# A change to a kernel

A Trainium2 kernel in raw Bass. Each change is traced through the code before it is run; then its result is given, and at the end why.

## The inputs

The reference program's inputs, by name, type and shape:

~~~text
x: float32 [100000, 16]
src: int32 [50000]
dst: int32 [50000]
edge_attr_2: float32 [50000, 2]
edge_attr_8: float32 [50000, 8]
edge_weight: float32 [50000]
node_vec1: float32 [100000, 1]
L0_gnn_weight: float32 [16]
L0_gnn_self_loop_weight: float32 []
L1_gnn_weight: float32 [4, 4, 16, 16]
L2_gnn_ln_g_n: float32 [16]
L2_gnn_ln_b_n: float32 [16]
L2_gnn_We_n: float32 [8, 128]
L2_gnn_be_n: float32 [128]
L2_gnn_Wr_n: float32 [16, 8]
L2_gnn_b_n: float32 [8]
L2_gnn_ln_g_r: float32 [16]
L2_gnn_ln_b_r: float32 [16]
L2_gnn_We_r: float32 [8, 128]
L2_gnn_be_r: float32 [128]
L2_gnn_Wr_r: float32 [16, 8]
L2_gnn_b_r: float32 [8]
L3_gnn_W_msg_tp: float32 [16, 8, 16]
L3_gnn_W_msg_lin: float32 [16, 16]
L3_gnn_W_upd_tp: float32 [16, 16, 16]
L3_gnn_W_upd_lin: float32 [16, 16]
~~~

## The kernel

This version passes the check below. Parts that the changes do not touch are left out, as marked.

~~~python
import concourse.bass as bass
from concourse import mybir
from contextlib import ExitStack
P = 128
N, E, D = 100000, 50000, 16
COLS = 784
NPAD = P * COLS
BC = 16
NB = COLS // BC
BW = BC * D
ROWS = 3
JB = 17
NBS = ROWS * JB
JW = JB * 28
CH = 112
NCH = COLS // CH
CW = CH * D
PER = CH // BC
FULL = N // COLS
LAST = N - FULL * COLS
WIDE = FULL // 16 * 16
ET = E // P
REST = E - ET * P
EC = 392
VS, GS = 14, 28
NAT = ET + 1
T = 440
G = 8
GROUPS = T // G
RING = 4
FD, FS = 21, 13
D_EW, D_SRC, D_LO, D_HI, D_REV, D_FWD = 0, 1, 2, 3, 4, 12
S_FWD, S_UV, S_DST, S_LO, S_HI = 0, 8, 10, 11, 12
T2 = 8
A9 = T2 + 1
HALF = 8
ZW = T
BLANKS = 20
EPS = 1e-5
class Steps:
    def __init__(self, eng, sem):
        self.eng, self.sem, self.k = eng, sem, 0
    def did(self, instruction):
        self.k += 1
        instruction.then_inc(self.sem, 1)
    def settle(self):
        self.eng.wait_ge(self.sem, self.k)
def build_gnn(nc, x_in, src_in, dst_in, attr2_in, attr8_in, attr8_rev_in, ew_in, w0_in, slw_in, w1_in,
# ... lines 49 to 52 left out
    ALU, ACT, AX = mybir.AluOpType, mybir.ActivationFunctionType, mybir.AxisListType
    NORM_MSG = float((D * T2) ** -0.5)
    NORM_UPD = float((D * D) ** -0.5)
    NORM_LIN = float(D ** -0.5)
    ctx = ExitStack()
    with ctx:
        def sb(name, shape, dt=f32):
            return ctx.enter_context(nc.sbuf_tensor(name, shape, dt))
        def sem(name):
            return ctx.enter_context(nc.semaphore(name))
        table = nc.dram_tensor("table", (NPAD, D), f32)
        rec_by = [nc.dram_tensor("edges_by_dst", (P * T, FD), f32),
                  nc.dram_tensor("edges_by_src", (P * T, FS), f32)]
        scan = [nc.dram_tensor(f"scan{s}", (P, T * BW), f32) for s in range(2)]
        scan_by_column = nc.dram_tensor("scan_by_column", (P, T * BW), f32)
# ... lines 68 to 70 left out
        natS = sb("natS", [P, NAT * FS])
        work = sb("work", [P, 9216])
        ident = sb("ident", [P, P])
# ... lines 74 to 83 left out
        small = sb("small", [P, 5 * CH])
        at_hi = [sb(f"at_hi{p}", [P, G * BC]) for p in range(2)]
        hats = [sb(f"hats{p}", [P, G * 8]) for p in range(2)]
        rowmask = sb("rowmask", [P, 8])
        eps = sb("eps", [P, 1])
# ... lines 89 to 102 left out
        def stage(words, dt=f32):
            nonlocal at
            at += words
            ap = x[:, at - words:at]
            return ap.bitcast(dt) if dt != f32 else ap
# ... lines 108 to 111 left out
        OH = h[:, 0:NBS * EC // 2].bitcast(bf16).rearrange("p (j u) -> p j u", j=NBS)
        JG = NBS * GS
# ... lines 114 to 130 left out
        sq = [work[:, (1 + i) * CW:(2 + i) * CW] for i in range(2)]
        nat_at = 0
        def late(words):
            nonlocal nat_at
            nat_at += words
            return natD[:, nat_at - words:nat_at]
# ... lines 137 to 143 left out
        basis = late(G * D)
        prod = late(2048)
        rootT = late(4 * P)
        rootH = late(2 * P)
        W4 = W1
        uA = prod[:, 0:CW]
        assert nat_at <= NAT * FD, nat_at
        sq2 = work[:, 3 * CW:4 * CW]
        small2 = natS[:, 4096:4096 + 4 * CH]
        outer, outerT = prod[:, 1024:1536], prod[:, 1536:2048]
        wide = [natS[:, i * 1024:(i + 1) * 1024] for i in range(4)]
        def sums_at(c, j):
            if c % 2:
                return work[:, 2048 + j * BW:2048 + (j + 1) * BW]
            o = 2048 + j * BW if j < 4 else nat_at - (PER - j) * BW
            return natD[:, o:o + BW]
        siluT, tC = work[:, 4096:4096 + CW], work[:, 4096 + CW:4096 + 2 * CW]
        tD = work[:, 0:CW]
        halves = [prod[:, i * 512:(i + 1) * 512] for i in range(4)]
        in_natS = [natS[:, i * 2048:(i + 1) * 2048] for i in range(2)]
        accs = [[prod, work[:, 6144:8192]], in_natS, in_natS, [work[:, 7168:9216], in_natS[1]]]
        psK = ctx.enter_context(nc.psum_tensor("psK", [P, 2048], f32))
        psX = ctx.enter_context(nc.psum_tensor("psX", [P, 2048], f32))
        psT = psX[:, 0:512]
        psP = [psX[:, 512:1024], psX[:, 1024:1536]]
        psR = psX[:, 1536:2048]
        product_at = psP + [psK[:, 0:512], psK[:, 512:1024]]
        raw = [psR[:, 256 + i * P:256 + (i + 1) * P] for i in range(2)]
        psQ = [psX[:, 0:1024], psX[:, 1024:2048]]
        pre = [ps[:, :].rearrange("p (b c) -> p b c", c=512)[:, 0:ROWS, 0:JW] for ps in (psX, psK)]
        mixb = psK[:, 0:CW]
        means = [psX[:, i * CH:(i + 1) * CH] for i in range(2)]
        sdevs = [psX[:, 512 + i * 512:512 + i * 512 + CH] for i in range(2)]
        masks = sem("masks")
        blanks = sem("blanks")
        cleared = sem("cleared")
        ids_in = sem("ids_in")
        attrs_in = sem("attrs_in")
        small_in = sem("small_in")
        weights = sem("weights")
        x_in_sem = sem("x_in")
        unstaged = sem("unstaged")
# ... lines 186 to 195 left out
        late_in = sem("late_in")
        w4_psum = sem("w4_psum")
        w4_ready = sem("w4_ready")
        stored = sem("stored")
        dve_step = sem("dve_step")
        names = ("taken", "outer", "bandT", "bandS", "prod", "used", "preact", "silu", "hats", "hatsraw",
                 "abs", "lo", "spread", "summed", "run")
        lacks = [("outer", "bandT", "bandS", "prod", "used", "preact", "silu", "hats", "hatsraw"),
                 ("taken", "preact", "silu"),
                 ("taken", "outer", "preact", "silu", "hats", "hatsraw"),
                 ("taken", "outer", "hats", "hatsraw")]
        ed = [{n: sem(f"e{l}_{n}") for n in names if n not in lacks[l]} for l in range(4)]
        gath = [sem(f"gath{k}") for k in range(RING)]
        rec_in = [sem(f"rec{k}") for k in range(RING)]
        run_out = [sem(f"out{p}") for p in range(2)]
        nnames = ("load0", "load1", "scaled", "mixed", "relu", "took", "center", "square", "varsum", "sdev", "norm",
                  "floor", "center2", "square2", "varsum2", "store")
        lacks = [("load0", "load1", "scaled", "mixed", "relu", "took", "floor", "center2", "square2", "varsum2"),
                 ("floor", "center2", "square2", "varsum2"), ("scaled", "mixed", "varsum"),
                 ("scaled", "mixed", "relu", "floor", "center2", "square2", "varsum2")]
        nd = [{n: sem(f"n{l}_{n}") for n in nnames if n not in lacks[l]} for l in range(4)]
        unames = ("load0", "load1", "filled", "emptied", "prod", "used", "half", "preact", "silu", "resid", "done")
        up = {n: sem(f"u_{n}") for n in unames}
        root_s = {n: sem(f"r_{n}") for n in ("rows", "rowsS", "sums", "added")}
        def v3(ap, f=D):
            return ap.rearrange("p (u f) -> p u f", f=f)
        def node_rows(t):
            return t.ap().rearrange("(p c) f -> p (c f)", p=P)
        def slots(s):
            return rec_by[s].ap().rearrange("(p t) f -> p (t f)", p=P)
        def at_chunk(t, c):
            return t[:, c * CW:(c + 1) * CW]
        FIELDS = [FD, FS]
        ORDER = [0, 1, 0, 1]
        LO, HI, ROW = [D_LO, S_LO], [D_HI, S_HI], [D_SRC, S_DST]
        def field(l, k, f, n=1):
            F = FIELDS[ORDER[l]]
            return v3(rec[k][:, 0:G * F], F)[:, :, f:f + n]
        def turns(g, n):
            return g // n + 1
        def past(l, k, n):
            return l * ((GROUPS - k + n - 1) // n)
        def fetched(l, g):
            return 16 * (past(l, g % RING, RING) + turns(g, RING))
        def gathered(l, g):
            return 16 * G * (past(l, g % RING, RING) + turns(g, RING))
        def kept_runs(l, g):
            return 16 * (past(l, g % 2, 2) + turns(g, 2))
        MASKS = 12
        CLEARED = 12
        IDS = 16 * 4
        ATTRS = 16 * 8
        SMALL = 16 * 2
        WEIGHTS = 16 * (2 + 8 * 13)
        LATE = 16 * 9
        NATIVE = 16 * NAT
        def last_run(c):
            return max(GROUPS - 2, (T - 1 - (NB - PER * (c + 1))) // G)
        def landed_run(c):
            return (T - 1 - (NB - PER * (c + 1))) // G
        TWOS = COLS // 8 - GROUPS
        def root_block(g):
            return (2 * g, 2) if g < TWOS else (g + TWOS, 1)
        QUADS = CH // 4
        DEEP = 4
        LAG = DEEP - 1
        PARTS = [(0, 4), (4, 3), (7, 4), (11, 3)]
        def bank_S(c, j):
            return 8 * c + j
        def bank_U(c, j):
            return 8 * c + 4 + j
        def products(q):
            return (wide[q % DEEP].rearrange("p (u k i) -> p u k i", k=D, i=D),
                    halves[q % DEEP].rearrange("p (u k i) -> p u k i", k=D, i=D // 2))
        block = ctx.enter_context(nc.Block())
        @block.sync
        def _(sp):
            def load(o, i, signal):
                sp.dma_start(o, i).then_inc(signal, 16)
            sp.wait_ge(cleared, CLEARED)
            with nc.allow_non_contiguous_dma(reason="the last column of edges and small weights"):
# ... lines 277 to 284 left out
                def empty(s):
                    w = BLANKS * FIELDS[s]
                    sp.dma_start(slots(s).rearrange("p (k w) -> p k w", w=w),
                                 blank[s][:, None, :].to_broadcast([P, T // BLANKS, w]))\
                        .then_inc(zeroed[s], 16)
# ... lines 290 to 316 left out
                for l in range(4):
                    s, e = ORDER[l], ed[l]
                    F = FIELDS[s]
                    def fetch(g):
                        sp.dma_start(rec[g % RING][:, 0:G * F], slots(s)[:, g * (G * F):(g + 1) * (G * F)])\
                            .then_inc(rec_in[g % RING], 16)
                    def keep_run(g):
                        sp.wait_ge(e["run"], G * g + G)
                        to = scan_by_column if l == 3 else scan[l % 2]
                        sp.dma_start(to.ap()[:, g * (G * BW):(g + 1) * (G * BW)], accs[l][g % 2])\
                            .then_inc(run_out[g % 2], 16)
# ... lines 328 to 341 left out
                    def runs_out(g):
                        for q in (g - 1, g):
                            sp.wait_ge(run_out[q % 2], kept_runs(l, q))
                    def last_tiles(c):
                        return [sp.value_load(last[s][0:1, bass.ds(j + c * PER, 1)], min_val=0, max_val=T - 1)
                                for j in range(PER)]
# ... lines 348 to 382 left out
        def _(pool):
            pool.memset(ident[:, :], 0.0).then_inc(masks, 1)
            pool.memset(lower[:, :], 1.0).then_inc(masks, 1)
            pool.memset(rowmask[:, :], 1.0).then_inc(masks, 1)
            pool.memset(padmask[:, :], 1.0).then_inc(masks, 1)
            pool.memset(allones[:, :], 1.0).then_inc(masks, 1)
            pool.iota(iota1[:, :], pattern=[[1, P]], base=1, channel_multiplier=0,
                      allow_small_or_imprecise_dtypes=True).then_inc(masks, 1)
            pool.iota(iotaT, pattern=[[1, T]], base=0, channel_multiplier=0,
                      allow_small_or_imprecise_dtypes=True).then_inc(masks, 1)
            for s in range(2):
                pool.memset(blank[s], 0.0).then_inc(blanks, 1)
# ... lines 395 to 410 left out
            def place(s):
                F, nat = FIELDS[s], (natD, natS)[s]
                pool.wait_ge(zeroed[s], 16)
                pool.wait_ge(copied, 6)
                for v in range(VS):
                    pool.wait_ge(places[s], v + 1)
                    for u in range(v * GS, min(v * GS + GS, NAT)):
                        n = REST if u == ET else P
                        pool.indirect_dma_start(
                            out=rec_by[s].ap(), out_offset=bass.IndirectOffsetOnAxis(ap=pos[s][0:n, u:u + 1], axis=0),
                            in_=nat[0:n, u * F:(u + 1) * F], in_offset=None).then_inc(placed[s], 16)
            place(0)
            for l in range(4):
                e = ed[l]
                used = e[("taken", "outer", "bandT", "bandT")[l]]
                F, f = FIELDS[ORDER[l]], ROW[ORDER[l]]
                pool.wait_ge(nd[l]["store"], 16 * NCH)
                for g in range(GROUPS):
                    k = g % RING
# ... lines 430 to 440 left out
            def finish(c):
                xs = x[:, bass.ds(c * CW, CW)]
                pool.wait_ge(up["emptied"], bank_U(c, 3) + 1)
                if c == 0:
                    pool.wait_ge(up["resid"], 1)
                nc.gpsimd.tensor_tensor(xs, xs, tC, ALU.add).then_inc(up["done"], 1)
            def update(c, first):
                for q in range(QUADS):
                    if q == 17 and not first:
                        finish(c - 1)
                    w, hf = products(q)
                    pool.wait_ge(up["used"], c * QUADS + (q + 1))
                    nc.gpsimd.tensor_tensor(hf, w[:, :, :, 0:8], w[:, :, :, 8:16], ALU.add).then_inc(up["half"], 1)
# ... lines 454 to 457 left out
        def _(pe):
            pe.wait_ge(masks, MASKS)
            def count(s):
                if s:
                    pe.wait_ge(kept, 1)
                for w, ps in ((allones, psX), (lower, psK)):
                    for b in range(ROWS):
                        if w is allones:
                            pe.wait_ge(in_block, ROWS * s + (b + 1))
                        for v in range(VS):
                            k = nc.tensor.matmul(v3(ps[:, b * 512:b * 512 + JW], GS), w[:, :],
                                                 OH[:, b * JB:(b + 1) * JB, v * GS:(v + 1) * GS],
                                                 start=v == 0, stop=v == VS - 1)
                    k.then_inc(counted, 1)
                pe.wait_ge(places[s], VS)
                nc.tensor.transpose(psK[:, 0:P], first128, ident[:, :]).then_inc(firstT, 1)
                pe.wait_ge(hits, s + 1)
                nc.tensor.matmul(psK[:, 512:512 + T], onesf, hitT, start=True, stop=True).then_inc(firstT, 1)
            count(0)
            count(1)
            pe.wait_ge(kept, 2)
            for l in range(4):
                e = ed[l]
                if l == 1:
                    pe.wait_ge(expanded, 1)
                if l == 2:
                    parts = [(s, 64 * q, 64, W2[s][:, q * 288:(q + 1) * 288]) for s in range(2) for q in range(2)]
                elif l == 3:
                    parts = [(0, 64 * m, 64, W3[:, m * 512:(m + 1) * 512]) for m in range(2)]
                else:
                    parts = []
# ... lines 489 to 503 left out
                def sums(q, half):
                    if half == 0:
                        pe.wait_ge(e["spread"], q + 1)
                        pe.wait_ge(e["lo"], q + 1)
                    if q:
                        pe.wait_ge(e["run"], q * G + (4 * half + 4 - G))
                    sums_of(q, range(4 * half, 4 * half + 4))
                def late_product(g, m):
                    s, row, high, w = parts[m]
                    if g == 1:
                        pe.wait_ge(e["used"], m + 1)
                    elif g > 1:
                        pe.wait_ge(e["run"], (g - 2) * G + 2 * (m - 1))
                    nc.tensor.matmul(psK[:, (m - 2) * 512:(m - 2) * 512 + w.shape[1]],
                                     featT[row:row + high, s * P:(s + 1) * P], w[row:row + high, :],
                                     start=True, stop=True).then_inc(e["prod"], 1)
                def upper_sums(g):
                    pe.wait_ge(e["spread"], g)
                    pe.wait_ge(e["lo"], g)
                    if g > 1:
                        pe.wait_ge(e["run"], (g - 1) * G)
                    sums_of(g - 1, range(4, 8))
                def lower_sums(g):
                    for b in range(2):
                        pe.wait_ge(e["used"], g * n + 3 + b)
                        sums_of(g - 1, (2 * b, 2 * b + 1))
                def product(g, m):
                    s, row, high, w = parts[m]
                    if g:
                        pe.wait_ge(e["used"], (g - 1) * n + (m + 1))
                    nc.tensor.matmul(psP[m % 2][:, 0:w.shape[1]], featT[row:row + high, s * P:(s + 1) * P],
                                     w[row:row + high, :],
                                     start=True, stop=True).then_inc(e["prod"], 1)
                def root_rows(g):
                    pe.wait_ge(root_s["rows"], g + 1)
                    for b in range(root_block(g)[1]):
                        nc.tensor.transpose(psT[:, 256 + b * P:256 + (b + 1) * P], rootH[:, b * P:(b + 1) * P],
                                            ident[:, :])
                def root_products(g):
                    pe.wait_ge(root_s["rowsS"], g + 1)
                    if g:
                        pe.wait_ge(root_s["added"], g)
                    for b in range(root_block(g)[1]):
                        for s in range(2):
                            kk = nc.tensor.matmul(psR[:, b * P:(b + 1) * P],
                                                  rootT[:, (2 * s + b) * P:(2 * s + b + 1) * P],
                                                  Wroot[s], start=s == 0, stop=s == 1)
                    kk.then_inc(root_s["sums"], 1)
                def outer_products(g):
                    pe.wait_ge(e["outer"], g + 1)
                    for m in range(4):
                        a = nc.tensor.transpose(psT[:, m * P:(m + 1) * P], outer[:, m * P:(m + 1) * P], ident[:, :])
                    a.then_inc(e["bandT"], 1)
                    pe.wait_ge(e["bandS"], g + 1)
                    if g:
                        pe.wait_ge(e["used"], g)
                    for m in range(4):
                        a = nc.tensor.matmul(psP[0][:, m * P:(m + 1) * P], outerT[:, m * P:(m + 1) * P], W1[:, 0:P],
                                             start=True, stop=True)
                    a.then_inc(e["prod"], 1)
# ... lines 564 to 579 left out
                        root_products(g)
                        if g:
                            upper_sums(g)
                            lower_sums(g)
                    elif g:
                        for half in range(2):
                            sums(g - 1, half)
                sums(GROUPS - 1, 0)
                sums(GROUPS - 1, 1)
                if l == 1:
                    pe.wait_ge(late_in, LATE)
                    nc.tensor.matmul(psR[:, 0:256], mlinT[0:D, :], upd[0:D, :], start=True, stop=True)\
                        .then_inc(w4_psum, 1)
                    pe.wait_ge(w4_ready, 1)
            def next_bank(n):
                if n >= 4:
                    pe.wait_ge(up["emptied"], n - 3)
                return (n % 4) * 512
            def silu_rows(c, j):
                pe.wait_ge(up["silu"], 2 * c + (1 + j // 2))
                o = next_bank(bank_S(c, j))
                b0, nb = PARTS[j]
                for b in range(nb):
                    k = nc.tensor.transpose(psK[:, o + b * P:o + (b + 1) * P], tC[:, (b0 + b) * P:(b0 + b + 1) * P],
                                            ident[:, :])
                k.then_inc(up["filled"], 1)
            def step_update(c, j):
                o = next_bank(bank_U(c, j))
                b0, nb = PARTS[j]
                for b in range(nb):
                    k = nc.tensor.matmul(psK[:, o + b * P:o + (b + 1) * P],
                                         siluT[:, (b0 + b) * P:(b0 + b + 1) * P], Wfin, start=True, stop=True)
                k.then_inc(up["filled"], 1)
# ... lines 613 to 637 left out
        def _(act):
            S = nc.scalar
            act.wait_ge(attrs_in, ATTRS)
            nd_, ns_ = v3(natD[:, :], FD), v3(natS[:, :], FS)
            S.activation(nd_[:, :, D_REV:D_REV + T2], v3(r8_s, T2)[:, 0:NAT, :], ACT.Copy).then_inc(copied, 1)
            S.activation(nd_[:, :, D_FWD + 1:D_FWD + A9], v3(a8_s, T2)[:, 0:NAT, :], ACT.Copy).then_inc(copied, 1)
            S.activation(nd_[:, :, D_EW], ew_s[:, 0:NAT], ACT.Copy).then_inc(copied, 1)
            S.activation(ns_[:, :, S_FWD:S_FWD + T2], v3(a8_s, T2)[:, 0:NAT, :], ACT.Copy).then_inc(copied, 1)
            S.activation(ns_[:, :, S_UV:S_UV + 2], v3(a2_s, 2)[:, 0:NAT, :], ACT.Copy).then_inc(copied, 1)
            var = small[:, CH:2 * CH]
            total2, sdev2 = small2[:, 2 * CH:3 * CH], small2[:, 3 * CH:4 * CH]
            def square(n, c, which=""):
                act.wait_ge(n["center" + which], c + 1)
                S.activation(sq2 if which else sq[c % 2], at_chunk(h, c), ACT.Square).then_inc(n["square" + which], 1)
            def root(n, c):
                act.wait_ge(n["varsum"], c + 1)
                S.activation(sdevs[c % 2], var, ACT.Sqrt, bias=eps[:, :], scale=1.0 / D).then_inc(n["sdev"], 1)
            def store(n, c):
                act.wait_ge(n["norm"], c + 1)
                act.dma_start(at_chunk(node_rows(table), c), at_chunk(h, c)).then_inc(n["store"], 16)
            def nodes(l):
                n = nd[l]
                def scaled(c):
                    if c:
                        act.wait_ge(n["took"], c)
                    S.activation(mixb, at_chunk(h, c), ACT.Copy, scale=slw1[:, :]).then_inc(n["scaled"], 1)
                def relu(c):
                    act.wait_ge(n["mixed"], c + 1)
                    S.activation(mixb, mixb, ACT.Relu).then_inc(n["relu"], 1)
                def odd_sums(c):
                    for q in (last_run(c) - 1, last_run(c)):
                        act.wait_ge(run_out[q % 2], kept_runs(0, q))
                    if c >= 2:
                        act.wait_ge(n["mixed"], c - 1)
                    for j in range(0, PER):
                        t = act.value_load(last[0][0:1, bass.ds(j + c * PER, 1)], min_val=0, max_val=T - 1)
                        act.dma_start(tin[1][:, bass.ds(j * BW, BW)], scan[0].ap()[:, bass.ds(t * BW, BW)])\
                            .then_inc(n["load1"], 16)
                if l == 2:
                    def root2(c):
                        act.wait_ge(n["varsum2"], c + 1)
                        S.activation(sdev2, total2, ACT.Sqrt).then_inc(n["sdev"], 1)
                    for c in range(NCH + 2):
                        if c >= 2:
                            root2(c - 2)
                        if c < NCH:
                            square(n, c)
                            if c:
                                act.wait_ge(n["center2"], c)
                            S.activation(uA, at_chunk(h, c), ACT.Relu).then_inc(n["relu"], 1)
                        if 1 <= c <= NCH:
                            square(n, c - 1, "2")
                        if c >= 2:
                            store(n, c - 2)
                    return
                if l == 1:
                    act.wait_ge(ed[0]["run"], GROUPS * G)
                    scaled(0)
                    act.wait_ge(ed[0]["summed"], GROUPS * 2)
                    odd_sums(1)
                for c in range(NCH + 1):
                    if l == 1 and c < NCH:
                        relu(c)
                        if c % 2 and c + 2 < NCH:
# ... lines 702 to 710 left out
            def edges(l):
                e = ed[l]
                def hat_factors(g):
                    k = g % RING
                    act.wait_ge(rec_in[k], fetched(l, g))
                    hv = hats[g % 2][:, :].rearrange("p (u c n) -> p u c n", c=2, n=4)
                    for m in range(4):
                        a = S.activation(hv[:, :, :, m], field(l, k, S_UV, 2), ACT.Abs, scale=1.5,
                                         bias=hatb[:, m:m + 1])
                    a.then_inc(e["hatsraw"], 1)
                    act.wait_ge(e["hatsraw"], g + 1)
                    S.activation(hats[g % 2][:, :], hats[g % 2][:, :], ACT.Relu, scale=-1.0, bias=one[:, :])\
                        .then_inc(e["hats"], 1)
                def partition_of(g):
                    to = at_lo[g % 2]
                    act.wait_ge(rec_in[g % RING], fetched(l, g))
                    if g >= 2:
                        act.wait_ge(e["summed"], (g - 1) * 2)
                    for t in range(G):
                        a = S.activation(to[:, t * P:(t + 1) * P], iota1[:, :], ACT.Abs,
                                         bias=field(l, g % RING, LO[ORDER[l]])[:, t, :])
                    a.then_inc(e["abs"], 1)
                    act.wait_ge(e["abs"], g + 1)
                    S.activation(to, to, ACT.Relu, scale=-1.0, bias=one[:, :]).then_inc(e["lo"], 1)
                def root_rows(g):
                    o, nb = root_block(g)
                    S.activation(rootH[:, 0:nb * P], h[:, o * P:(o + nb) * P], ACT.Copy).then_inc(root_s["rows"], 1)
                def features(g):
                    act.wait_ge(e["bandT"], g + 1)
                    if l == 1:
                        S.activation(outerT, psT, ACT.Copy).then_inc(e["bandS"], 1)
                        return
                    ps = psT[:, (g % 2) * P:(g % 2 + 1) * P]
# ... lines 744 to 762 left out
                for g in range(GROUPS):
# ... lines 764 to 768 left out
                    if l == 3:
                        act.wait_ge(e["preact"], g + 1)
                        S.activation(raw[g % 2], basis, ACT.Silu, scale=NORM_MSG).then_inc(e["silu"], 1)
            def expand():
                act.wait_ge(weights, WEIGHTS)
# ... lines 774 to 796 left out
            HW = CW // 2
            def emptied(n, out, j, scale=1.0):
                act.wait_ge(up["filled"], n + 1)
                b0, nb = PARTS[j]
                o = (n % 4) * 512
                return S.activation(out[:, b0 * P:(b0 + nb) * P], psK[:, o:o + nb * P], ACT.Copy, scale=scale)\
                    .then_inc(up["emptied"], 1)
            def silu(c, half):
                act.wait_ge(up["preact"], 2 * c + (half + 1))
                S.activation(tC[:, half * HW:(half + 1) * HW], tD[:, half * HW:(half + 1) * HW], ACT.Silu,
                             scale=NORM_UPD).then_inc(up["silu"], 1)
            def move(c, j):
                emptied(bank_S(c, j), siluT, j)
            def take_update(c, j):
                emptied(bank_U(c, j), tC, j, NORM_LIN)
            def store_out(c):
                for a, b in ((0, WIDE), (WIDE, FULL)):
                    act.dma_start(out[a * COLS:b * COLS, :].rearrange("(p c) f -> p (c f)", c=COLS)
                                  [:, bass.ds(c * CW, CW)], x[a:b, bass.ds(c * CW, CW)]).then_inc(stored, 16)
# ... lines 816 to 845 left out
        def _(dve):
            V = nc.vector
            own = Steps(dve, dve_step)
            def clear(t, value=0.0):
                V.memset(t, value).then_inc(cleared, 1)
# ... lines 851 to 866 left out
            def bc(ap, f=D):
                return ap[:, :, None].to_broadcast([P, ap.shape[1], f])
# ... lines 869 to 888 left out
            def sort(s):
# ... lines 890 to 900 left out
                A, B, C, I = tiny
# ... lines 902 to 904 left out
                def b4(t):
                    return t.rearrange("p (b j) -> p b j", b=ROWS)
# ... lines 907 to 934 left out
                for v in range(VS):
# ... lines 936 to 945 left out
                    V.scalar_tensor_tensor(pos[s][:, v * GS:(v + 1) * GS], posi[1], float(T), posi[2],
                                           ALU.mult, ALU.add).then_inc(places[s], 1)
                    if v < VS - 1:
                        own.did(V.tensor_tensor(nxt, hit, now, ALU.add))
# ... lines 950 to 955 left out
                dve.wait_ge(firstT, 2 * s + 2)
                V.tensor_scalar(keep[s][:, :], psK[:, 512:512 + T], -1.0, 1.0, ALU.mult, ALU.add).then_inc(kept, 1)
            var = small[:, CH:2 * CH]
            mean2, floor2, total2, sdev2 = [small2[:, i * CH:(i + 1) * CH] for i in range(4)]
            def load_wait(n, c):
                dve.wait_ge(n[f"load{c % 2}"], 16 * PER * (c // 2 + 1))
            def mean_of(t, m):
                own.did(V.tensor_reduce(m, v3(t), AX.X, ALU.add))
            def center(t, m, c, done):
                V.scalar_tensor_tensor(v3(at_chunk(h, c)), bc(m), -1.0 / D, v3(t), ALU.mult, ALU.add).then_inc(done, 1)
            def nodes(l):
                n = nd[l]
                if l == 2:
                    return nodes_twice(n)
                def mix(c):
                    load_wait(n, c)
                    dve.wait_ge(n["scaled"], c + 1)
                    V.tensor_tensor(mixb, mixb, tin[c % 2], ALU.add).then_inc(n["mixed"], 1)
                if l == 0:
                    dve.wait_ge(x_in_sem, 16 * 4)
                for c in range(NCH + 1):
                    if c < NCH:
                        xs = at_chunk(x, c)
                        if l == 1:
                            mix(c)
                            dve.wait_ge(n["relu"], c + 1)
                            V.scalar_tensor_tensor(xs, mixb, 1.0, xs, ALU.min, ALU.add)\
                                .then_inc(n["took"], 1)
                            dve.wait_ge(n["took"], c + 1)
                        if l == 3:
                            load_wait(n, c)
                            V.tensor_tensor(xs, xs, tin[c % 2], ALU.add).then_inc(n["took"], 1)
                            dve.wait_ge(n["took"], c + 1)
                        mean_of(xs, means[c % 2])
                    if c:
                        dve.wait_ge(n["square"], c)
                        V.tensor_reduce(var, v3(sq[(c - 1) % 2]), AX.X, ALU.add).then_inc(n["varsum"], 1)
                    if c < NCH:
                        own.settle()
                        center(xs, means[c % 2], c, n["center"])
                    if c:
                        sdev, hs = sdevs[(c - 1) % 2], at_chunk(h, c - 1)
                        dve.wait_ge(n["sdev"], c)
                        own.did(V.reciprocal(sdev, sdev))
                        own.settle()
                        V.scalar_tensor_tensor(v3(hs), v3(hs), 0.0, bc(sdev), ALU.max, ALU.mult).then_inc(n["norm"], 1)
            def nodes_twice(n):
                for c in range(NCH + 2):
                    if c < NCH:
                        xs = at_chunk(x, c)
                        load_wait(n, c)
                        V.tensor_tensor(xs, xs, tin[c % 2], ALU.add).then_inc(n["took"], 1)
                        dve.wait_ge(n["took"], c + 1)
                        mean_of(xs, means[c % 2])
                    if c >= 2:
                        dve.wait_ge(n["square2"], c - 1)
                        own.did(V.tensor_reduce(var, v3(sq2), AX.X, ALU.add))
                    if c < NCH or c >= 2:
                        own.settle()
                    if c >= 2:
                        V.scalar_tensor_tensor(total2, var, 1.0 / D, floor2, ALU.mult, ALU.add)\
                            .then_inc(n["varsum2"], 1)
                    if c < NCH:
                        center(xs, means[c % 2], c, n["center"])
                    if 1 <= c <= NCH:
                        dve.wait_ge(n["square"], c)
                        if c >= 2:
                            dve.wait_ge(n["varsum2"], c - 1)
                        own.did(V.tensor_reduce(var, v3(sq[(c - 1) % 2]), AX.X, ALU.add))
                        dve.wait_ge(n["relu"], c)
                        own.did(V.tensor_reduce(mean2, v3(uA), AX.X, ALU.add))
                        own.settle()
                        V.tensor_scalar(floor2, var, EPS / D, EPS * EPS, ALU.mult, ALU.add).then_inc(n["floor"], 1)
                        dve.wait_ge(n["floor"], c)
                        center(uA, mean2, c - 1, n["center2"])
                    if c >= 2:
                        hs = at_chunk(h, c - 2)
                        dve.wait_ge(n["sdev"], c - 1)
                        own.did(V.reciprocal(sdev2, sdev2))
                        own.settle()
                        V.tensor_tensor(v3(hs), v3(hs), bc(sdev2), ALU.mult).then_inc(n["norm"], 1)
            def edges(l):
                s, e = ORDER[l], ed[l]
                acc = accs[l]
                def columns(g):
                    dve.wait_ge(rec_in[g % RING], fetched(l, g))
                    own.did(V.tensor_tensor(v3(at_hi[g % 2][:, :], BC), iota16[:, None, :].to_broadcast([P, G, BC]),
                                            field(l, g % RING, HI[s]).to_broadcast([P, G, BC]), ALU.is_equal))
                def spread_out(g):
                    par = g % 2
                    V.tensor_tensor(spread[par].rearrange("p (u c f) -> p u c f", c=BC, f=D),
                                    v3(at_hi[par][:, :], BC)[:, :, :, None].to_broadcast([P, G, BC, D]),
                                    v3(raw[par])[:, :, None, :].to_broadcast([P, G, BC, D]), ALU.mult)\
                        .then_inc(e["spread"], 1)
                def run(q):
                    par = q % 2
                    for t in range(G):
# ... lines 1053 to 1062 left out
                        V.scalar_tensor_tensor(acc[par][:, t * BW:(t + 1) * BW], was,
                                               keep[s][:, q * G + t:q * G + t + 1], psK[:, t * BW:(t + 1) * BW],
                                               ALU.mult, ALU.add).then_inc(e["run"], 1)
                def hat_of(k, coordinate):
                    return hats[k % 2][:, :].rearrange("p (u c n) -> p u c n", c=2, n=4)[:, :, coordinate, :]
                def outer_rows(g):
                    k = g % RING
                    dve.wait_ge(e["hats"], g + 1)
                    dve.wait_ge(gath[k], gathered(l, g))
                    V.tensor_tensor(outer.rearrange("p (u b i) -> p u b i", b=4, i=D),
                                    v3(rows[k][:, :])[:, :, None, :].to_broadcast([P, G, 4, D]),
                                    hat_of(k, 1)[:, :, :, None].to_broadcast([P, G, 4, D]), ALU.mult)\
                        .then_inc(e["outer"], 1)
                def messages(g):
                    k, par = g % RING, g % 2
                    if l == 0:
                        dve.wait_ge(gath[k], gathered(l, g))
                        V.tensor_tensor(v3(raw[par]), v3(rows[k][:, :]),
                                        field(l, k, D_EW).to_broadcast([P, G, D]), ALU.mult).then_inc(e["taken"], 1)
                        columns(g)
                        dve.wait_ge(e["taken"], g + 1)
# ... lines 1084 to 1097 left out
                    elif l == 2:
                        columns(g)
                        for m in range(4):
# ... lines 1101 to 1103 left out
                            V.tensor_tensor(prod[:, m * 288:(m + 1) * 288]
                                            .rearrange("p (u o t) -> p u o t", o=HALF, t=A9),
                                            product_at[m][:, 0:288].rearrange("p (u o t) -> p u o t", o=HALF, t=A9),
                                            at.to_broadcast([P, 4, HALF, A9]), ALU.mult).then_inc(e["used"], 1)
                        dve.wait_ge(e["used"], g * 4 + 4)
                        dve.wait_ge(root_s["sums"], g + 1)
# ... lines 1110 to 1113 left out
                    else:
                        columns(g)
                        for m in range(2):
                            dve.wait_ge(e["prod"], g * 2 + (m + 1))
                            V.tensor_tensor(prod[:, m * 512:(m + 1) * 512].rearrange("p (u h j) -> p u h j", h=D, j=T2),
                                            psP[m % 2].rearrange("p (u h j) -> p u h j", h=D, j=T2),
                                            field(l, k, S_FWD, T2)[:, 4 * m:4 * m + 4, None, :]
                                            .to_broadcast([P, 4, D, T2]), ALU.mult).then_inc(e["used"], 1)
                        dve.wait_ge(e["used"], g * 2 + 2)
                        V.tensor_reduce(v3(basis), prod[:, 0:1024].rearrange("p (u h j) -> p u h j", h=D, j=T2),
                                        AX.X, ALU.add).then_inc(e["preact"], 1)
                def root(g):
                    o, nb = root_block(g)
                    xs = x[:, o * P:(o + nb) * P]
                    dve.wait_ge(root_s["sums"], g + 1)
                    V.tensor_tensor(xs, xs, psR[:, 0:nb * P], ALU.add).then_inc(root_s["added"], 1)
                    dve.wait_ge(root_s["added"], g + 1)
                    V.tensor_tensor(v3(xs), v3(xs), bias16[:, None, :].to_broadcast([P, nb * 8, D]), ALU.add)
# ... lines 1132 to 1137 left out
                def residual(g):
                    o, nb = root_block(g)
                    xs, hs = [t[:, o * P:(o + nb) * P] for t in (x, h)]
                    k = V.tensor_tensor(xs, xs, hs, ALU.add)
                    if g == GROUPS - 1:
                        k.then_inc(up["resid"], 1)
# ... lines 1144 to 1179 left out
            def halved(c, q):
                dve.wait_ge(up["half"], c * QUADS + (q + 1))
                k = V.tensor_reduce(v3(tD[:, 64 * q:64 * q + 64]), products(q)[1], AX.X, ALU.add)
                if (q + 1) % (QUADS // 2) == 0:
                    k.then_inc(up["preact"], 1)
# ... lines 1185 to 1212 left out
_INS = ["x", "src", "dst", "edge_attr_2", "edge_attr_8", "edge_attr_8_reversed", "edge_weight", "L0_gnn_weight",
# ... lines 1214 to 1217 left out
def kernel(**inputs):
# ... lines 1219 to 1225 left out
    for name in _INS:
# ... lines 1227 to 1229 left out
        args.append(nc.dram_tensor(f"in_{name}_dram", a.shape, _mybir.dt.from_np(a.dtype), kind="ExternalInput").ap())
    out = nc.dram_tensor("out_0_dram", (N, D), _mybir.dt.float32, kind="ExternalOutput").ap()
# ... lines 1232 to 1235 left out
~~~

## The check

Each version is built for the chip and then run in the instruction-level simulator with its race detector on. The run must end, and the outputs must be finite and agree with the reference within bounds. A version can fail by a data race, a semaphore race, a deadlock, NaN or inf, wrong values, a read of memory that it has not written, or a refusal by the build. The simulator fills memory that was never written with NaN and refuses most reads of bytes that still belong to an earlier tile.

## Change 1, to the kernel above

~~~diff
--- before.py
+++ after.py
@@ -150,6 +150,8 @@
         assert nat_at <= NAT * FD, nat_at
         sq2 = work[:, 3 * CW:4 * CW]
         small2 = natS[:, 4096:4096 + 4 * CH]
+        centering = natS[:, 4096 + 4 * CH:4096 + 4 * CH + P]
+        eps2 = natS[:, 4096 + 4 * CH + P:4096 + 4 * CH + P + 1]
         outer, outerT = prod[:, 1024:1536], prod[:, 1536:2048]
         wide = [natS[:, i * 1024:(i + 1) * 1024] for i in range(4)]
         def sums_at(c, j):
@@ -173,6 +175,8 @@
         pre = [ps[:, :].rearrange("p (b c) -> p b c", c=512)[:, 0:ROWS, 0:JW] for ps in (psX, psK)]
         mixb = psK[:, 0:CW]
         means = [psX[:, i * CH:(i + 1) * CH] for i in range(2)]
+        psV = psX[:, 1536:1536 + CH]
+        CENTERED = [(psX[:, 0:1536], 0, 1536), (psK[:, 1792:2048], 1536, CW)]
         sdevs = [psX[:, 512 + i * 512:512 + i * 512 + CH] for i in range(2)]
         masks = sem("masks")
         blanks = sem("blanks")
@@ -209,10 +213,10 @@
         rec_in = [sem(f"rec{k}") for k in range(RING)]
         run_out = [sem(f"out{p}") for p in range(2)]
         nnames = ("load0", "load1", "scaled", "mixed", "relu", "took", "center", "square", "varsum", "sdev", "norm",
-                  "floor", "center2", "square2", "varsum2", "store")
-        lacks = [("load0", "load1", "scaled", "mixed", "relu", "took", "floor", "center2", "square2", "varsum2"),
-                 ("floor", "center2", "square2", "varsum2"), ("scaled", "mixed", "varsum"),
-                 ("scaled", "mixed", "relu", "floor", "center2", "square2", "varsum2")]
+                  "turned", "center2", "square2", "moved", "varsum2", "store")
+        lacks = [("load0", "load1", "scaled", "mixed", "relu", "took", "turned", "center2", "square2", "moved", "varsum2"),
+                 ("turned", "center2", "square2", "moved", "varsum2"), ("scaled", "mixed"),
+                 ("scaled", "mixed", "relu", "center2", "square2", "moved", "varsum2")]
         nd = [{n: sem(f"n{l}_{n}") for n in nnames if n not in lacks[l]} for l in range(4)]
         unames = ("load0", "load1", "filled", "emptied", "prod", "used", "half", "preact", "silu", "resid", "done")
         up = {n: sem(f"u_{n}") for n in unames}
@@ -476,6 +480,34 @@
             count(0)
             count(1)
             pe.wait_ge(kept, 2)
+            def node_sums(l):
+                n = nd[l]
+                for c in range(NCH):
+                    pe.wait_ge(n["center"], c + 1)
+                    if c:
+                        pe.wait_ge(n["square"], c)
+                    for b in range(CW // P):
+                        if l == 2 and c and b == 12:
+                            pe.wait_ge(n["square2"], c)
+                            pe.wait_ge(n["moved"], c)
+                        k = nc.tensor.transpose(psK[:, b * P:(b + 1) * P],
+                                                h[:, c * CW + b * P:c * CW + (b + 1) * P], ident[:, :])
+                    k.then_inc(n["turned"], 1)
+                    if l == 2:
+                        pe.wait_ge(n["relu"], c + 1)
+                        for b in range(CW // P):
+                            if b == 12:
+                                pe.wait_ge(n["square"], c + 1)
+                            to = psX[:, b * P:(b + 1) * P] if b < 12 else psK[:, (b + 2) * P:(b + 3) * P]
+                            k = nc.tensor.matmul(to, uA[:, b * P:(b + 1) * P], centering, start=True, stop=True)
+                        k.then_inc(n["center2"], 1)
+                    pe.wait_ge(n["square"], c + 1)
+                    if c:
+                        pe.wait_ge(n["varsum2"] if l == 2 else n["sdev"], c)
+                    for b in range(CW // P):
+                        k = nc.tensor.matmul(psV[:, b * 8:(b + 1) * 8], sq[0][:, b * P:(b + 1) * P],
+                                             rowmask[:, :], start=True, stop=True)
+                    k.then_inc(n["varsum"], 1)
             for l in range(4):
                 e = ed[l]
                 if l == 1:
@@ -586,7 +618,10 @@
                             sums(g - 1, half)
                 sums(GROUPS - 1, 0)
                 sums(GROUPS - 1, 1)
+                if l == 1 or l == 2:
+                    node_sums(l + 1)
                 if l == 1:
+                    pe.wait_ge(nd[2]["moved"], NCH)
                     pe.wait_ge(late_in, LATE)
                     nc.tensor.matmul(psR[:, 0:256], mlinT[0:D, :], upd[0:D, :], start=True, stop=True)\
                         .then_inc(w4_psum, 1)
@@ -673,22 +708,48 @@
                         t = act.value_load(last[0][0:1, bass.ds(j + c * PER, 1)], min_val=0, max_val=T - 1)
                         act.dma_start(tin[1][:, bass.ds(j * BW, BW)], scan[0].ap()[:, bass.ds(t * BW, BW)])\
                             .then_inc(n["load1"], 16)
+                def square_turned(c):
+                    if c:
+                        act.wait_ge(n["varsum"], c)
+                    S.activation(sq[0], psK[:, 0:CW], ACT.Square).then_inc(n["square"], 1)
                 if l == 2:
                     def root2(c):
                         act.wait_ge(n["varsum2"], c + 1)
-                        S.activation(sdev2, total2, ACT.Sqrt).then_inc(n["sdev"], 1)
+                        S.activation(sdev2, total2, ACT.Sqrt, bias=eps2, scale=1.0 / D).then_inc(n["sdev"], 1)
                     for c in range(NCH + 2):
-                        if c >= 2:
-                            root2(c - 2)
                         if c < NCH:
-                            square(n, c)
+                            act.wait_ge(n["turned"], c + 1)
                             if c:
                                 act.wait_ge(n["center2"], c)
-                            S.activation(uA, at_chunk(h, c), ACT.Relu).then_inc(n["relu"], 1)
-                        if 1 <= c <= NCH:
-                            square(n, c - 1, "2")
+                            S.activation(uA, psK[:, 0:CW], ACT.Relu).then_inc(n["relu"], 1)
                         if c >= 2:
                             store(n, c - 2)
+                        if c < NCH:
+                            square_turned(c)
+                        if 1 <= c <= NCH:
+                            root2(c - 1)
+                        if c < NCH:
+                            act.wait_ge(n["center2"], c + 1)
+                            if c:
+                                act.wait_ge(n["varsum2"], c)
+                            for ps, a, b in CENTERED:
+                                k = S.activation(sq2[:, a:b], ps, ACT.Square)
+                            k.then_inc(n["square2"], 1)
+                            for ps, a, b in CENTERED:
+                                k = S.activation(h[:, c * CW + a:c * CW + b], ps, ACT.Copy)
+                            k.then_inc(n["moved"], 1)
+                    return
+                if l == 3:
+                    for c in range(NCH + 1):
+                        if c < NCH:
+                            act.wait_ge(n["turned"], c + 1)
+                            square_turned(c)
+                        if c:
+                            store(n, c - 1)
+                        if c < NCH:
+                            act.wait_ge(n["varsum"], c + 1)
+                            S.activation(sdevs[c % 2], psV, ACT.Sqrt, bias=eps[:, :], scale=1.0 / D)\
+                                .then_inc(n["sdev"], 1)
                     return
                 if l == 1:
                     act.wait_ge(ed[0]["run"], GROUPS * G)
@@ -987,53 +1048,49 @@
                             V.tensor_tensor(xs, xs, tin[c % 2], ALU.add).then_inc(n["took"], 1)
                             dve.wait_ge(n["took"], c + 1)
                         mean_of(xs, means[c % 2])
-                    if c:
+                    if c and l != 3:
                         dve.wait_ge(n["square"], c)
                         V.tensor_reduce(var, v3(sq[(c - 1) % 2]), AX.X, ALU.add).then_inc(n["varsum"], 1)
                     if c < NCH:
                         own.settle()
                         center(xs, means[c % 2], c, n["center"])
                     if c:
+                        if l == 3:
+                            dve.wait_ge(n["turned"], c)
                         sdev, hs = sdevs[(c - 1) % 2], at_chunk(h, c - 1)
                         dve.wait_ge(n["sdev"], c)
                         own.did(V.reciprocal(sdev, sdev))
                         own.settle()
                         V.scalar_tensor_tensor(v3(hs), v3(hs), 0.0, bc(sdev), ALU.max, ALU.mult).then_inc(n["norm"], 1)
             def nodes_twice(n):
+                own.did(V.memset(eps2, EPS * EPS))
+                own.did(V.scalar_tensor_tensor(v3(centering), rowmask[:, :, None].to_broadcast([P, 8, D]), -1.0 / D,
+                                               v3(ident[:, :]), ALU.mult, ALU.add))
                 for c in range(NCH + 2):
                     if c < NCH:
                         xs = at_chunk(x, c)
                         load_wait(n, c)
                         V.tensor_tensor(xs, xs, tin[c % 2], ALU.add).then_inc(n["took"], 1)
                         dve.wait_ge(n["took"], c + 1)
-                        mean_of(xs, means[c % 2])
-                    if c >= 2:
-                        dve.wait_ge(n["square2"], c - 1)
-                        own.did(V.tensor_reduce(var, v3(sq2), AX.X, ALU.add))
-                    if c < NCH or c >= 2:
+                        mean_of(xs, small[:, 0:CH])
                         own.settle()
-                    if c >= 2:
-                        V.scalar_tensor_tensor(total2, var, 1.0 / D, floor2, ALU.mult, ALU.add)\
-                            .then_inc(n["varsum2"], 1)
-                    if c < NCH:
-                        center(xs, means[c % 2], c, n["center"])
-                    if 1 <= c <= NCH:
-                        dve.wait_ge(n["square"], c)
-                        if c >= 2:
-                            dve.wait_ge(n["varsum2"], c - 1)
-                        own.did(V.tensor_reduce(var, v3(sq[(c - 1) % 2]), AX.X, ALU.add))
-                        dve.wait_ge(n["relu"], c)
-                        own.did(V.tensor_reduce(mean2, v3(uA), AX.X, ALU.add))
-                        own.settle()
-                        V.tensor_scalar(floor2, var, EPS / D, EPS * EPS, ALU.mult, ALU.add).then_inc(n["floor"], 1)
-                        dve.wait_ge(n["floor"], c)
-                        center(uA, mean2, c - 1, n["center2"])
+                        center(xs, small[:, 0:CH], c, n["center"])
                     if c >= 2:
                         hs = at_chunk(h, c - 2)
                         dve.wait_ge(n["sdev"], c - 1)
                         own.did(V.reciprocal(sdev2, sdev2))
                         own.settle()
                         V.tensor_tensor(v3(hs), v3(hs), bc(sdev2), ALU.mult).then_inc(n["norm"], 1)
+                    if 1 <= c <= NCH:
+                        dve.wait_ge(n["square2"], c)
+                        own.did(V.tensor_reduce(var, v3(sq2), AX.X, ALU.add))
+                        dve.wait_ge(n["varsum"], c)
+                        dve.wait_ge(n["moved"], c)
+                        if c >= 2:
+                            dve.wait_ge(n["norm"], c - 1)
+                        own.settle()
+                        V.scalar_tensor_tensor(total2, psV, EPS, var, ALU.mult, ALU.add)\
+                            .then_inc(n["varsum2"], 1)
             def edges(l):
                 s, e = ORDER[l], ed[l]
                 acc = accs[l]
~~~

### Trace

1. The hunks in order.
   - `centering = natS[:, 4096+448 : +128]` and `eps2`, one column after it (CH=112, so columns 4544..4671 and 4672).
   - `psV = psX[:, 1536:1648]` (bank 3 of psX). `CENTERED` is psX 0:1536 and psK 1792:2048, mapped to 0:1536 and 1536:1792.
   - Semaphore names: "floor" goes, "turned" and "moved" arrive, and the `lacks` tuples change.
   - PE gains `node_sums(l)`, called after the edges of layers 1 and 2 for node layers 2 and 3, plus a wait on `nd[2]["moved"]`.
   - ACT has new loops for l == 2 and l == 3.
   - DVE: l == 3 no longer reduces variance, and `nodes_twice` is rewritten.

2. Semaphore names. nd[2] lacks scaled and mixed, so it has turned, center2, square2, moved, varsum, varsum2, relu, sdev, norm, center and square. nd[3] lacks scaled, mixed, relu, center2, square2, moved and varsum2, so it has turned, varsum, sdev, square, center, norm and took. Every name used by the new code exists. Old total: 16 names per layer, less 10+4+3+7 = 24, gives 40. New: 17 per layer = 68, less 11+5+2+7 = 25, gives 43. Three more semaphores are taken. The file's visible total: ed has 15·4 less 9+3+6+4 = 22, so 38; up 11; root 4; gath 4, rec 4, out 2. That makes 63+43 = 106 plus a few dozen singles, under the 256 on the core, of which some are reserved.

3. Shapes. CW = 112·16 = 1792 = 14·128. A turned block is 128 columns = 8 nodes × 16 features of each partition. After the transpose, the partition is (u, f) and the free index is the original partition. `rowmask` [P, 8] must be the indicator of partition/16 == column; its affine selects are in left-out lines. The same mask serves `centering`: for row p and column (u, f), -1/16 where u equals p//16, plus the identity, the centering matrix. It is symmetric, so its orientation is immaterial.

4. Values in layer 2. h chunk holds centred x. PE transposes it into psK. ACT writes uA = relu(psK), transposed. `matmul(to, uA block, centering)` computes uA.T @ centering, giving [original partition, (u, f)] of relu minus its mean: untransposed and centred. ACT squares it into sq2 and copies it to h. DVE reduces sq2 into var = Σ(relu centred)². sq[0] = psK² in transposed layout, and psV[:, b*8:] = sq.T @ rowmask = Σ centred² per node, [partition, 8]. Both psV and var are therefore node-ordered.
   Old formula: floor = Σx²·EPS/D + EPS², total = var/D + floor, sqrt. New: total2 = psV·EPS + var, sqrt(total2/D + EPS²). These are equal. `eps2` holds EPS², about 1e-10, fine in fp32.

5. PSUM collisions and write-after-read in layer 2, c = 0. PE waits center ≥ 1, transposes 14 blocks into psK 0:1792 (banks 0–3, the last to column 1792), and increments turned. ACT waits turned 1 and writes uA, relu 1. PE waits relu 1 and writes psX banks 0–2 with b = 0..11. Meanwhile ACT does square_turned, reading psK, a different tensor. At b = 12 PE waits square ≥ 1, then writes psK columns 14·128 = 1792..1919 and 1920..2047, bank 3. That bank was being read by the square, now ended; the Relu precedes relu 1. Then center2.
   PE next waits square 1 (met) and writes psV, psX bank 3. Who else touches psX bank 3 or psX 0–2? ACT reads psX 0:1536 after center2, different banks. DVE reads psV after varsum. No unordered shared bank here.

6. c = 1. PE waits center 2 and square 1, and transposes blocks 0..11 into psK banks 0–2. ACT may be reading psK 1792:2048 in bank 3, so only b ≥ 12 clashes; PE waits square2 1 and moved 1 there. Are psK 0:1536 readers done? Relu 0 and square 0 are. For psX: centering matmuls of c=1 overwrite psX 0:1536, whose readers are ACT's square2 and moved of c=0. PE has waited moved 1 already at b == 12. That ordering holds.
   psV for c=1: PE waits varsum2 ≥ 1, after the DVE read. sq[0] rewritten by ACT at c=1 after varsum 1. This too is ordered.

7. uA overwrite at c=1: ACT waits center2 ≥ 1, PE's last read of uA. `uA` = prod[:, 0:CW], prod in natD, last used by layer-1 edges. `turned` ≥ 1 follows PE's last sums. In accs, layer 1 uses in_natS: natS 0:4096. prod's readers in layer 1 are DVE, whose center follows; outer/outerT live there but are layer 0/1 PE reads, program-ordered before node_sums. DVE's writes to prod in layer 1 end before its `center` increments in engine order; "preact" is waited by ACT (step lines left out), and the last run is later still. The old code had ACT write uA after the center wait as well.

8. sq2 = work[:, 3CW:4CW] = 5376..7168. sq[0] = work CW:2CW, sq[1] no longer used in layer 2. tin presumably elsewhere (left-out lines). ACT writes sq2 at c after varsum2 ≥ c, following DVE's var reduce. For c=1: varsum2 ≥ 1, and the reduce settled before. Closed. CENTERED's two squares have only the last increment; ScalarE queues are strict FIFO, and the first op's completion before the second's is the pattern throughout (`a.then_inc` at the end of loops).

9. h chunk. DVE center writes, PE transpose reads, ACT Copy writes after center2. Read by PE before turned, which ACT waited. DVE norm at c+2 waits sdev ≥ c-1, i.e. sdev of chunk c-2. Is the h copy (moved) ordered before? At DVE iteration c-1 it waited moved ≥ c-1, i.e. chunk c-2 moved. Good. Norm output in place; store follows norm ≥ c-1.
   ACT store(c-2) waits norm c-1, while ACT's order at iteration c is: turned(c), center2 ≥ c, relu, store(c-2), square, root2(c-1), and so on.

10. Deadlock check, with loop iteration c=2. ACT store(0) needs norm 1: DVE iteration 2, after center(2), needs sdev ≥ 1. sdev 1 comes from root2(0) at ACT iteration 1, which needs varsum2 ≥ 1, from DVE iteration 1, which needs square2 1, varsum 1 and moved 1, all of ACT/PE iteration 0. PE varsum 1 needs square 1. Fine.
    ACT iteration 1: turned 2 needs PE c=1: center 2 (DVE iteration 1, before the var part), square 1, and moved 1. Then relu 2, square_turned(1) waits varsum 1. PE centering c=1 waits square 2 at b=12. root2(0) waits varsum2 1. Then center2 ≥ 2, varsum2 ≥ 1. No cycle.
    DVE iteration 2: norm(0) needs sdev 1, then square2 ≥ 2, varsum 2 (PE needs varsum2 ≥ 1), moved 2, norm ≥ 1. Met.
    End, c = NCH = 7: ACT store(5) needs norm 6, from DVE iteration 7 with sdev ≥ 6 from root2(5) at ACT iteration 6. root2(6) at iteration 7 needs varsum2 7, from DVE iteration 7. c=8: DVE sdev ≥ 7; store(6) norm 7. Closed.

11. sdev2/total2 hazards. DVE writes total2 (chunk 1) at iteration 2; ACT's root2(0) read of total2 is ordered by sdev ≥ 1, waited at DVE iteration 2. ACT root2(1) writes sdev2 at iteration 2 after varsum2 ≥ 2; DVE's norm(0) read sdev2 and waited norm ≥ 1 before varsum2 2.
    Mean buffer small[:, 0:CH]: written, settled, read by center; rewritten next iteration. VectorE is strict FIFO, and norm/var instructions with settles on later own counts intervene. DVE center reads x and tracks took.

12. eps2 and centering, written by DVE in `nodes_twice`, before any center increment; `own.did` is settled by the first own.settle before center(0). PE waits center, relu (ACT waits turned). Readers ordered: ACT root2 via varsum2. centering's columns 4544..4672 lie in natS, NAT·FS = 391·13 = 5083 wide. Adjacent natS users: accs 0:4096, wide 0:4096. Tenants above 4672 in lines 137–143 and W2/W3 are unseen; `late` cuts natD, not natS. small2 already lived at 4096..4543.
    Old tenants of natS at 4544 are the source rows, scattered by the Pool DMA `placed[1]`. Is DVE ordered after that by the layer-1 edges? Fetching layer 1 needs placed[1], whose waits on SP lie in lines left out, but rec_in follows them. small2 had the same relation. The memset uses an immediate 1e-10, legal in SBUF.

13. Could `rowmask` be altered or be a different shape? `masks` count 12 includes the selects. `rowmask` is [P, 8] and is never in the printed writes elsewhere.

14. Entry to node_sums(2) on PE: psK and psX were used by layer 1. The first transposes write psK 0:1792 after center 1. DVE run reads of psK come before center on DVE; strict FIFO, but completion? The old `mixb` was for layer 1 only. DVE's center incremented after earlier took waits; FIFO completion covers it, and taps `run` is waited by SP for scans, on whose DMA load_wait depends. load0 of chunk 0 in layer 2 requires landed runs only up to `last_run(0)` or `landed_run(0)`. The PE write itself is behind center ≥ 1, which DVE issues after its layer-1 runs, and those carry `e["run"]` increments.

15. Layer 3. psK is transposed after center(c+1) and square ≥ c. `means` sits in psX bank 0, `sdevs` in banks 1 and 2, psV in bank 3. PE rewrites psV after sdev ≥ c. ACT rewrites sdevs[c%2] after store(c-1) waited norm ≥ c. DVE's in-place norm waits turned ≥ c, so PE has read h. sq[0] is behind varsum ≥ c. No clash shows here.

16. The exit of `node_sums(2)`. The next PE lines are `pe.wait_ge(nd[2]["moved"], NCH)`, `pe.wait_ge(late_in, LATE)`, then `matmul(psR[:, 0:256], ...)`. psR = psX[:, 1536:2048] and psV = psX[:, 1536:1648], so the matmul overwrites all 112 psV columns. Who still reads psV of chunk 6? DVE, at iteration c = 7: `V.scalar_tensor_tensor(total2, psV, EPS, var, ...)`, signalling varsum2 = 7.
    Inside node_sums the largest varsum2 wait is at c = 6, value 6, covering chunk 5's read only. moved ≥ 7 is raised by ACT after its copies, and DVE itself waits moved ≥ 7 before reading psV. So moved = 7 releases the PE write and the DVE read at the same moment, and nothing orders them.

17. Can `late_in` close it? It counts nine DMAs (LATE = 16·9) loading late weights; the issuing SP lines are left out, and no printed line ties them to varsum2. The old code placed this wait right after the layer-1 sums. `w4_ready` comes after the matmul. On timing, DVE's reduce of 1792 elements starts at square2 = 7 while ACT does its two copies, so the psV read falls right around moved = 7. Bank 3 is also then written by TensorE and read by VectorE, which the Trainium skill's PSUM page names as a collision, with wrong reads.

18. Forecast. Names, layouts, the algebra and the steady-state handshakes trace cleanly. The fault is the unordered pair of the w4 matmul into psR and DVE's last psV read. The race detector should report it before wrong values appear in an output. The remaining doubt is the unseen late_in schedule.

Verdict before the run: it fails with a data race (chance of passing: 13 in 100).

### Result

The version failed with a data race.

~~~text
PsumBankConflict: PSUM bank conflict (core 0): DVE READ(psX) and the earlier PE WRITE(psX) both use PSUM bank 7, partitions 0-31, and nothing orders them: the earlier instruction is PE instruction #1787 and engine DVE is only synchronized with PE instructions through #1786.
Prior Instruction I-14748 :  PE Matmult wait:S[late_in]>=144 out=[dt.float32@psX_set+1536:[[2048, 128], [1, 256]]] in=[dt.float32@natD_set+4736:[[8211, 16], [1, 256]], dt.float32@natD_set+4608:[[8211, 16], [1, 128]]] start_tensor_calc=True stop_tensor_calc=True tile_size=(32, 128) tile_position=(0, 0)  update:S[w4_psum]++1
Current Instruction I-27632 : DVE TensorScalarPtr wait:S[dve_step]>=634 out=[dt.float32@natS_set+4320:[[5083, 128], [1, 112]]] in=[dt.float32@psX_set+1536:[[2048, 128], [1, 112]], 0.00001, dt.float32@small_set+112:[[560, 128], [1, 112]]] op0=AluOpType.mult reverse0=False op1=AluOpType.add reverse1=False apply_transpose=False is_tensor_scalar_addr=False is_scalar_tensor_tensor=True is_tensor_tensor_scan=False negate_second_output=False  update:S[n2_varsum2]++1
~~~

## Trying a fix

Step 16 found it: the prior write is the w4 matmul into `psR` (PE #1787), the current read DVE's `psV` in `total2`. Bank 7 is psX bank 3. PE must wait for the read's own signal, `varsum2` at NCH, which also follows DVE's wait on `moved`.

~~~diff
--- before.py
+++ after.py
@@ -622,5 +622,5 @@
                     node_sums(l + 1)
                 if l == 1:
-                    pe.wait_ge(nd[2]["moved"], NCH)
+                    pe.wait_ge(nd[2]["varsum2"], NCH)
                     pe.wait_ge(late_in, LATE)
                     nc.tensor.matmul(psR[:, 0:256], mlinT[0:D, :], upd[0:D, :], start=True, stop=True)\
~~~

The count reaches 7 only when DVE has finished reading `psV` of chunk 6, so the matmul follows every reader of bank 7. DVE raises it without needing `w4_psum`: the failing run reached that read with the matmul still unordered against it, so a new cycle is unlikely. The risk left is a fault in layer 3 or the values that this stop hid; steps 4 and 15 hold there. Chance of passing: 80 in 100.

The patched version passed the check.

The run confirms that waiting for `varsum2` at NCH orders the matmul after the last `psV` read, and that nothing behind the stop fails the check; the patched version was not run on a chip. The patch cures the fault. It gives up only the matmul's freedom to run before that read has ended, which was the fault, and keeps the whole change. The try's "must wait for the read's own signal" is too strict: a count that is raised only after the read, such as `sdev` at NCH, would order the pair too. The printed lines show no second place to mend.

## Why change 1 failed

The rule is in the code of `node_sums`: a PSUM region that another engine reads is rewritten only after a wait that follows the last read. Before the change these lines needed no such wait, because `psV` did not exist and `nodes_twice` kept its variance sums in SBUF. Results on a chip could be wrong too (not run): the matmul can replace the sums before they are read, or collide with the read as step 17 says.

The trace in hindsight. The trace's forecast was right, and step 16 decided it. Step 9 has one false index: "DVE norm at c+2 waits sdev ≥ c-1"; at iteration c+2 the code waits for c+1, while c-1 belongs to iteration c. Its conclusion stands. Step 7 calls the reads of `outer` and `outerT` "layer 0/1 PE reads", but `lacks[0]` removes `outer`, `bandT` and `bandS` from layer 0, so they are layer 1 reads only; its ordering argument is unaffected. The same step says that ACT waits for "preact" in layer 1, but `lacks[1]` of `ed` removes `preact`, so layer 1 has no such signal; the engine order of DVE, which the step also names, carries the point. Step 17's timing, "right around moved = 7", was a guess. The failing run settles its doubt about `late_in`: the matmul carried that wait and was still unordered with the read. Steps 3 and 13 rested on left-out lines for `rowmask`, and steps 12 and 14 on left-out lines for earlier tenants and loads. The patched version's pass supports these but does not print them.

To carry over. When a change gives a PSUM bank a new reader on another engine than its writer, find the next write to that bank after the loop, under any alias and at any columns, and check that its wait counts an increment raised after the last read, be it the reader's own or a later one, not a signal that only releases the reader.
